# Earlier x prefetch for regions 1 and 2, a new slot for region 1's last tile, a later turn of the "a" matrices, and a reordered vector set-up

A Trainium2 kernel in raw Bass, reviewed for correctness before it was run.

## The reference

~~~python
import numpy as np
import jax
import jax.numpy as jnp
def _softmax(x, axis=-1):
    return jax.nn.softmax(x, axis=axis)
def _gelu(x):
    return jax.nn.gelu(x, approximate=True)
def _silu(x):
    return jax.nn.silu(x)
def _sigmoid(x):
    return jax.nn.sigmoid(x)
def _layernorm(x, axis=-1, eps=1e-05):
    m = jnp.mean(x, axis=axis, keepdims=True)
    v = jnp.var(x, axis=axis, keepdims=True)
    return (x - m) / jnp.sqrt(v + eps)
def _scatter_add(tgt, idx, src, axis=0):
    return tgt.at[idx].add(src)
def _segment_sum(src, seg, n):
    return jax.ops.segment_sum(src, seg, n)
kernel_name = 'mk_conv_seq_d2_conv_nchw16_r2_356d16'
def setup_inputs(seed: int=0):
    np.random.seed(seed)
    _w = jnp.asarray
    def _rec_inputs():
        import jax
        import jax.numpy as jnp
        _gk = jax.random.key(seed)
        x = -7.109e-05 + 0.9999 * jax.random.normal(jax.random.fold_in(_gk, 1), (1, 16, 1024, 1024), jnp.float32)
        return x
    x = _rec_inputs()
    def _L0_conv_setup():
        import jax, jax.numpy as jnp
        import numpy as np
        EPS = 1e-06
        key = jax.random.key(seed)
        k0, k1, k2 = jax.random.split(key, 3)
        B, H, S, MW = (1, 16, 1024, 32)
        x = jax.random.normal(k0, (B, H, S, S), dtype=jnp.float32)
        W1 = jax.random.normal(k1, (1, MW), dtype=jnp.float32)
        b1 = jnp.zeros((MW,), dtype=jnp.float32)
        W2 = jax.random.normal(k2, (MW, H), dtype=jnp.float32) * (1.0 / np.sqrt(MW))
        b2 = jnp.zeros((H,), dtype=jnp.float32)
        c = jnp.float32(0.1)
        L_multiplier = jnp.float32(1.0)
        init_L = jnp.float32(512.0)
        return {'x': x, 'W1': W1, 'b1': b1, 'W2': W2, 'b2': b2, 'c': c, 'L_multiplier': L_multiplier, 'init_L': init_L}
    _L0_conv_all = _L0_conv_setup()
    _L0_conv_in = {k: v for k, v in _L0_conv_all.items() if k in ('W1', 'b1', 'W2', 'b2', 'c', 'L_multiplier', 'init_L')}
    del _L0_conv_all
    def _L1_conv_setup():
        import jax, jax.numpy as jnp
        import numpy as np
        B, N, T, S = (1, 16, 1024, 1024)
        G, I = (1, 2)
        M = N // G
        key = jax.random.key(seed)
        ks = jax.random.split(key, 8)
        return {'inputs': jax.random.normal(ks[0], (B, N, T, S), dtype=jnp.float32), 'qw1': jax.random.normal(ks[1], (B, T, G, I, M), dtype=jnp.float32) * 0.05, 'qw2': jax.random.normal(ks[2], (B, T, G, I, M), dtype=jnp.float32) * 0.05, 'kw1': jax.random.normal(ks[3], (B, S, G, I, M), dtype=jnp.float32) * 0.05, 'kw2': jax.random.normal(ks[4], (B, S, G, I, M), dtype=jnp.float32) * 0.05, 'qdd': jax.random.normal(ks[5], (B, T, G, M), dtype=jnp.float32) * 0.05, 'kdd': jax.random.normal(ks[6], (B, S, G, M), dtype=jnp.float32) * 0.05, 'w': jax.random.normal(ks[7], (G, M, M), dtype=jnp.float32) * 0.02}
    _L1_conv_all = _L1_conv_setup()
    _L1_conv_in = {k: v for k, v in _L1_conv_all.items() if k in ('qw1', 'qw2', 'kw1', 'kw2', 'qdd', 'kdd', 'w')}
    del _L1_conv_all
    return {'x': x, 'L0_conv_W1': _L0_conv_in['W1'], 'L0_conv_b1': _L0_conv_in['b1'], 'L0_conv_W2': _L0_conv_in['W2'], 'L0_conv_b2': _L0_conv_in['b2'], 'L0_conv_c': _L0_conv_in['c'], 'L0_conv_L_multiplier': _L0_conv_in['L_multiplier'], 'L0_conv_init_L': _L0_conv_in['init_L'], 'L1_conv_qw1': _L1_conv_in['qw1'], 'L1_conv_qw2': _L1_conv_in['qw2'], 'L1_conv_kw1': _L1_conv_in['kw1'], 'L1_conv_kw2': _L1_conv_in['kw2'], 'L1_conv_qdd': _L1_conv_in['qdd'], 'L1_conv_kdd': _L1_conv_in['kdd'], 'L1_conv_w': _L1_conv_in['w']}
def reference(x, L0_conv_W1, L0_conv_b1, L0_conv_W2, L0_conv_b2, L0_conv_c, L0_conv_L_multiplier, L0_conv_init_L, L1_conv_qw1, L1_conv_qw2, L1_conv_kw1, L1_conv_kw2, L1_conv_qdd, L1_conv_kdd, L1_conv_w):
    import jax
    import jax.numpy as jnp
    def _L0_conv_ref(x, W1, b1, W2, b2, c, L_multiplier, init_L):
        import jax, jax.numpy as jnp
        import numpy as np
        EPS = 1e-06
        S = x.shape[-1]
        idx = jnp.arange(S)
        rel = jnp.tril(idx[:, None] - idx[None, :]).astype(jnp.float32)
        threshold = jnp.abs(L_multiplier * init_L)
        pos = jnp.maximum(rel.max(axis=-1), threshold)[:, None]
        nd = jnp.log(jnp.abs(c * rel) + 1.0) / (jnp.log(jnp.abs(c * pos) + 1.0) + EPS)
        nd = nd.astype(x.dtype)
        h = jax.nn.relu(nd[..., None] * W1[0] + b1)
        bias = jnp.einsum('qkm,mh->qkh', h, W2) + b2
        return x + bias.transpose(2, 0, 1)[None]
    def _L1_conv_ref(inputs, qw1, qw2, kw1, kw2, qdd, kdd, w):
        import jax, jax.numpy as jnp
        import numpy as np
        B, N, T, S = (1, 16, 1024, 1024)
        G, I = (1, 2)
        M = N // G
        b, n, t, s = inputs.shape
        g, m = (w.shape[0], w.shape[1])
        x = inputs.reshape(b, g, m, t, s)
        wi = w + jnp.eye(m, dtype=w.dtype)
        ret = jnp.einsum('BGMTS,GMN->BGNTS', x, wi)
        hq = jnp.einsum('BGMTS,BTGIM->BGITS', x, qw1)
        ret = ret + jnp.einsum('BGITS,BTGIM->BGMTS', hq, qw2)
        hk = jnp.einsum('BGMTS,BSGIM->BGITS', x, kw1)
        ret = ret + jnp.einsum('BGITS,BSGIM->BGMTS', hk, kw2)
        ret = ret + jnp.einsum('BGMTS,BTGM->BGMTS', x, qdd)
        ret = ret + jnp.einsum('BGMTS,BSGM->BGMTS', x, kdd)
        return ret.reshape(b, n, t, s)
    def _gn(v, G=8, eps=1e-05):
        B_, C_, H_, W_ = v.shape
        g = v.reshape(B_, G, C_ // G, H_, W_)
        m = jnp.mean(g, axis=(2, 3, 4), keepdims=True)
        s = jnp.var(g, axis=(2, 3, 4), keepdims=True)
        return ((g - m) / jnp.sqrt(s + eps)).reshape(v.shape)
    def _ln_c(v, eps=1e-06):
        m = jnp.mean(v, axis=1, keepdims=True)
        s = jnp.var(v, axis=1, keepdims=True)
        return (v - m) / jnp.sqrt(s + eps)
    def _ln_t(v, eps=1e-05):
        m = jnp.mean(v, axis=-1, keepdims=True)
        s = jnp.var(v, axis=-1, keepdims=True)
        return (v - m) / jnp.sqrt(s + eps)
    def _to_tokens(v):
        B_, C_, H_, W_ = v.shape
        return v.reshape(B_, C_, H_ * W_).transpose(0, 2, 1)
    def _from_tokens(t, like):
        B_, C_, H_, W_ = like.shape
        return t.transpose(0, 2, 1).reshape(B_, C_, H_, W_)
    x = _L0_conv_ref(x, L0_conv_W1, L0_conv_b1, L0_conv_W2, L0_conv_b2, L0_conv_c, L0_conv_L_multiplier, L0_conv_init_L)
    x = _L1_conv_ref(x, L1_conv_qw1, L1_conv_qw2, L1_conv_kw1, L1_conv_kw2, L1_conv_qdd, L1_conv_kdd, L1_conv_w)
    return x
_drawn_inputs = setup_inputs
def setup_inputs(seed=0):
    import zlib
    import numpy as np
    out = dict(_drawn_inputs(seed))
    spreads = {'L0_conv_b1': (0.0, 0.1), 'L0_conv_b2': (0.0, 0.1)}
    factors = {'L1_conv_qw1': 4.033, 'L1_conv_qw2': 4.011, 'L1_conv_kw1': 3.98, 'L1_conv_kw2': 3.996}
    for name, (base, spread) in spreads.items():
        noise = np.random.default_rng([zlib.crc32(name.encode()), seed]).standard_normal(out[name].shape)
        drawn = base * np.exp(spread * noise) if base else spread * noise
        out[name] = jnp.asarray(drawn.astype(out[name].dtype))
    for name, factor in factors.items():
        out[name] = (out[name] * factor).astype(out[name].dtype)
    return out
~~~

## The kernel before

This version passed the check below.

~~~python
import concourse.bass as bass
from concourse import mybir
F32 = mybir.dt.float32
ALU = mybir.AluOpType
ACT = mybir.ActivationFunctionType
P = 128
H = 16
S = 1024
W = 128
BLOCKS = S // W
GS = 2
GROUPS = BLOCKS // GS
GP = H * GS
HID = 32
SLOTS = P // HID
ROWS = 8
COLS = ROWS * W
COL_TILES = W // ROWS
BANK = 512
REGION_TILES = (8,) + (15,) * 8
REGIONS = len(REGION_TILES)
FIRST_TILE = [sum(REGION_TILES[:k]) for k in range(REGIONS)]
ALL_TILES = S // ROWS
HALF_TILES = ALL_TILES // 2
HOME_TILES = max(REGION_TILES)
HOMES = 3
STORE_PIECES = {8: (2, 3, 3), 15: (2, 3, 3, 3, 4)}
LAST_STORES = (2, 3, 3, 3, 2, 1, 1)
LOAD_PIECES = {8: (1, 3, 4), 15: (1, 3, 3, 3, 4, 1)}
PORTIONS = (3, 3, 2)
SHARED_PORTIONS = (2, 2)
CHUNK = 32
CHUNK_TILES = CHUNK // ROWS
CHUNKS = S // CHUNK
A_RING = 2
UNIT = 16
UNIT_TILES = UNIT // ROWS
UNITS = S // UNIT
A_UNIT = H * GS * UNIT
RING = 3
SETUP_TILES = 4
TURN_AT = 4
PART = S // 2
TABLE = S + W - 1
DMA = 16
BLOCK_ORDER = (0, 4, 1, 5, 2, 6, 3, 7)
PER_PIECE = BLOCKS * DMA
EPS = 1e-6
SMALL_SCRATCH = 256
def build(nc, x, W1, b1, W2, b2, c, L_mult, init_L, qw1, qw2, kw1, kw2, qdd, kdd, w, out):
    a_mats = nc.dram_tensor("a_mats", (CHUNKS, H, H, CHUNK), F32, kind="Internal").ap()
    b_mats = nc.dram_tensor("b_mats", (BLOCKS, H, H, W), F32, kind="Internal").ap()
    late_scales = nc.dram_tensor("late_scales", (P, PART), F32, kind="Internal").ap()
    from contextlib import ExitStack
    with ExitStack() as ctx:
        def sb(name, shape):
            return ctx.enter_context(nc.sbuf_tensor(name, shape, F32))
        def sem(name):
            return ctx.enter_context(nc.semaphore(name))
        homes = sb("homes", [P, HOMES * HOME_TILES * COLS])
        mats_b = sb("mats_b", [P, GS * H * W])
        mats_in = sb("mats_in", [P, A_RING * H * CHUNK])
        mats_a = sb("mats_a", [P, 2 * A_UNIT])
        own_block = sb("own_block", [P, GS])
        hidden = sb("hidden", [P, RING, COLS])
        log_table = sb("log_table", [P, TABLE])
        row_scale = sb("row_scale", [P, PART])
        w2_blocks = sb("w2_blocks", [P, 2, P // 2])
        w1_col = sb("w1_col", [P, 1])
        b1_col = sb("b1_col", [P, 1])
        b2_col = sb("b2_col", [P, 2])
        relu_b1 = sb("relu_b1", [P, 1])
        zero_col = sb("zero_col", [P, 1])
        slot_col = sb("slot_col", [P, 1])
        c_col = sb("c_col", [P, 1])
        thr_col = sb("thr_col", [P, 3])
        spare_0 = homes[:, (REGION_TILES[0] + 1) * COLS:HOME_TILES * COLS]
        spare_2 = homes[:, (2 * HOME_TILES + REGION_TILES[0]) * COLS:HOMES * HOME_TILES * COLS]
        comp = {"a": spare_2[:, 0:2048], "b": spare_2[:, 2048:4096]}
        term = {"a": spare_0[:, 0:2048], "b": spare_2[:, 4096:6144]}
        turned = term
        first = {"a": spare_2[:, 6144:6400], "b": spare_2[:, 6400:6656]}
        second = {"a": spare_2[:, 6656:6912], "b": spare_2[:, 6912:7168]}
        diag = {"a": spare_0[:, 2048:2176], "b": spare_0[:, 2176:2304]}
        w_eye = spare_0[:, 2304:2560]
        ident = spare_0[:, 2560:2688]
        w2_rows = spare_0[:, 2688:2704]
        scale_late = spare_0[:, 2816:2816 + PART]
        main = ctx.enter_context(nc.psum_tensor("main", [P, 2, COLS], F32))
        bias = ctx.enter_context(nc.psum_tensor("bias", [P, 2, COLS], F32))
        weights_in = {"a": sem("weights_in_a"), "b": sem("weights_in_b")}
        consts_in = sem("consts_in")
        w2_in = sem("w2_in")
        w1_in = sem("w1_in")
        b2_in = sem("b2_in")
        zeroed = sem("zeroed")
        mats_zeroed = sem("mats_zeroed")
        own_made = sem("own_made")
        indices_made = sem("indices_made")
        ident_made = sem("ident_made")
        dve_step = sem("dve_step")
        w2_placed = sem("w2_placed")
        logs_wanted = sem("logs_wanted")
        logs_made = sem("logs_made")
        tables_made = sem("tables_made")
        comp_made = sem("comp_made")
        scales_out = sem("scales_out")
        scales_in = sem("scales_in")
        mats_out = {"a": sem("mats_out_a"), "b": sem("mats_out_b")}
        relu_b1_made = sem("relu_b1_made")
        table_loaded = sem("table_loaded")
        const_bias_made = sem("const_bias_made")
        const_bias_read = sem("const_bias_read")
        x_in = [sem(f"x_in{i}") for i in range(6)]
        a_in = [sem(f"a_in{i}") for i in range(A_RING)]
        unit_ready = sem("unit_ready")
        b_in = sem("b_in")
        nd_ready = sem("nd_ready")
        hidden_ready = sem("hidden_ready")
        hidden_used = sem("hidden_used")
        y_ready = sem("y_ready")
        y_const_ready = sem("y_const_ready")
        main_ready = sem("main_ready")
        main_taken = [sem(f"main_taken{i}") for i in range(2)]
        out_done = [sem(f"out_done{i}") for i in range(len(LAST_STORES))]
        def tile_of(k, T):
            return FIRST_TILE[k] + T
        def groups_of(u):
            return 1 if u < HALF_TILES else 2
        def hidden_index(u, g):
            return u + max(0, u - HALF_TILES) + g
        def hidden_tile(u, g):
            return hidden[:, hidden_index(u, g) % RING, :]
        def turned_tile(part, half):
            return half if part == "b" else 2 + TURN_AT + half
        def b_tile(k, C):
            if k == 0:
                return 2 + C + (2 if C >= TURN_AT else 0)
            return SETUP_TILES + FIRST_TILE[k] + COL_TILES * k + C
        def a_tile(k, T):
            return SETUP_TILES + FIRST_TILE[k] + COL_TILES * (k + 1) + T
        def a_tile_of(u):
            k = max(r for r in range(REGIONS) if FIRST_TILE[r] <= u)
            return a_tile(k, u - FIRST_TILE[k])
        def emptied(i):
            return main_taken[i % 2], i // 2 + 1
        def bias_step(k, T):
            return 1 + T * (COL_TILES + REGION_TILES[k] - 3) // (REGION_TILES[k + 1] - 1)
        def bias_tile_at(k, s):
            if k + 1 < REGIONS:
                for T in range(REGION_TILES[k + 1]):
                    if bias_step(k, T) == s:
                        return T
            return None
        def place_of_row(u):
            k = max(r for r in range(REGIONS) if FIRST_TILE[r] <= u)
            return k, COL_TILES + u - FIRST_TILE[k]
        def place_of_bias(u):
            k = max(r for r in range(REGIONS) if FIRST_TILE[r] <= u)
            return (k - 1, bias_step(k - 1, u - FIRST_TILE[k])) if k else (-1, u)
        def place_of_unit(w):
            return place_of_row((w - 1) * UNIT_TILES - 1) if w >= 2 else (0, COL_TILES - 4)
        def chunk_behind(u):
            if u == 0:
                return A_RING
            v, odd = divmod(u + 2 * CHUNK_TILES + 1, CHUNK_TILES)
            return v if odd == 0 and A_RING < v < CHUNKS else None
        def steps(k):
            return range(COL_TILES + REGION_TILES[k])
        def piece_start(sizes, i):
            return sum(sizes[:i])
        def times(pieces, i, k):
            return sum(i < len(pieces(r)) for r in range(k + 1))
        def store_pieces(k):
            return LAST_STORES if k == REGIONS - 1 else STORE_PIECES[REGION_TILES[k]]
        def load_pieces(k):
            return LOAD_PIECES[REGION_TILES[k]]
        def piece_of(sizes, T):
            return min(i for i in range(len(sizes)) if T < sum(sizes[:i + 1]))
        def x_landed(k, T):
            i = piece_of(load_pieces(k), T)
            return x_in[i], times(load_pieces, i, k) * PER_PIECE
        low_half, high_half, whole = slice(0, P // 2), slice(P // 2, P), slice(0, P)
        def y_slot(k, T):
            return k % HOMES * HOME_TILES + T
        def x_slot(k, T):
            return (y_slot(k, T) + 1) % (HOMES * HOME_TILES)
        def mixed_slot(k, T):
            return (k + 2) % HOMES * HOME_TILES + T
        def y_rows(into, k, T, b):
            at = homes[into, y_slot(k, T) * COLS:y_slot(k, T) * COLS + COLS]
            return at.rearrange("p (j s b) -> p b j s", s=W, b=2)[:, b]
        def x_rows(of, k, T, b):
            at = homes[of, x_slot(k, T) * COLS:x_slot(k, T) * COLS + COLS]
            return at.rearrange("p (j b s) -> p b j s", s=W, b=2)[:, b]
        def mixed_columns(k, C):
            at = homes[:, mixed_slot(k, 0) * COLS:mixed_slot(k, REGION_TILES[k]) * COLS]
            return at.rearrange("p (t s) -> p t s", s=W)[:, :, C * ROWS:(C + 1) * ROWS]
        def column_sums(k, C):
            half = main[:, b_tile(k, C) % 2, :].rearrange("p (s t) -> p t s", s=ROWS)
            return half[:, 0:REGION_TILES[k] * ROWS, :]
        def of_block(tensor, pitch, b, offset, dims):
            start = (b // GS) * GP + b % GS
            return bass.AP(tensor, start * pitch + offset, [[GS * pitch, H]] + dims)
        def home_rows(b, slot, n):
            return of_block(homes, HOMES * HOME_TILES * COLS, b, slot * COLS, [[W, n], [1, W]])
        def store_block(eng, k, i, b):
            T, n = piece_start(store_pieces(k), i), store_pieces(k)[i] * ROWS
            t0 = tile_of(k, T) * ROWS
            return eng.dma_start(out[0, :, t0:t0 + n, b * W:(b + 1) * W], home_rows(b, mixed_slot(k, T), n))
        def is_shared(k, i):
            return k == REGIONS - 1 or i == len(store_pieces(k)) - 1
        def portions_of(k, i):
            return SHARED_PORTIONS if is_shared(k, i) else PORTIONS
        def portion_blocks(k, i, p):
            sizes = portions_of(k, i)
            return BLOCK_ORDER[sum(sizes[:p]):sum(sizes[:p + 1])]
        def portions_at(k, s):
            found = []
            for r, step in ((k - 1, s + REGION_TILES[k - 1] if k else -1), (k, s - COL_TILES)):
                if r < 0:
                    continue
                for i in range(len(store_pieces(r))):
                    p = step - piece_start(store_pieces(r), i + 1)
                    if 0 <= p < len(portions_of(r, i)):
                        found.append((r, i, p))
            return found
        def rank_one(eng, part, i, dst):
            shape = [P, BLOCKS, H, H]
            u = first[part].rearrange("p (b i m) -> p b i m", b=BLOCKS, i=2)[:, :, i, :]
            v = second[part].rearrange("p (b i m) -> p b i m", b=BLOCKS, i=2)[:, :, i, :]
            return eng.tensor_tensor(dst.rearrange("p (b m n) -> p b m n", b=BLOCKS, m=H),
                                     u.unsqueeze(3).to_broadcast(shape), v.unsqueeze(2).to_broadcast(shape), ALU.mult)
        def diagonal(ap, blocks):
            return bass.AP(ap.tensor, ap.offset, [list(ap.ap[0]), [H * H, blocks], [H + 1, H]])
        block = ctx.enter_context(nc.Block())
        @block.sync
        def _(sp):
            def load_compact(part, v1, v2, vd):
                for dst, src in ((first[part], v1), (second[part], v2)):
                    sp.dma_start(dst.rearrange("p (b i) -> p b i", b=BLOCKS),
                                 src.rearrange("o (b p) g i m -> p (o b) (g i m)", p=P)).then_inc(weights_in[part], DMA)
                sp.dma_start(diag[part].rearrange("p (b m) -> p b m", b=BLOCKS),
                             vd.rearrange("o (b p) g m -> p (o b) (g m)", p=P)).then_inc(weights_in[part], DMA)
            def load_x(k, i):
                T, n = piece_start(load_pieces(k), i), load_pieces(k)[i]
                if k >= 1 and T + 1 >= HOME_TILES:
                    sp.wait_ge(out_done[0], times(store_pieces, 0, k - 1) * PER_PIECE)
                elif k >= 2 and T + 1 < REGION_TILES[k - 2]:
                    left = piece_of(store_pieces(k - 2), min(T + n, REGION_TILES[k - 2] - 1))
                    sp.wait_ge(out_done[left], times(store_pieces, left, k - 2) * PER_PIECE)
                t0 = tile_of(k, T) * ROWS
                for b in BLOCK_ORDER:
                    sp.dma_start(home_rows(b, x_slot(k, T), n * ROWS),
                                 x[0, :, t0:t0 + n * ROWS, b * W:(b + 1) * W]).then_inc(x_in[i], DMA)
            def load_mats_a(v):
                if v >= A_RING:
                    sp.wait_ge(unit_ready, (v - A_RING + 1) * (CHUNK // UNIT))
                for g in range(GROUPS):
                    src = bass.AP(a_mats.tensor, v * H * H * CHUNK, [[H * CHUNK, H], [0, GS], [1, H * CHUNK]])
                    sp.dma_start(mats_in[GP * g:GP * (g + 1), v % A_RING * H * CHUNK:(v % A_RING + 1) * H * CHUNK], src)\
                        .then_inc(a_in[v % A_RING], DMA)
            def store_upper(k, i):
                taken, count = emptied(a_tile(k, piece_start(store_pieces(k), i + 1) - 1))
                sp.wait_ge(taken, count)
                for b in BLOCK_ORDER[sum(SHARED_PORTIONS):]:
                    store_block(sp, k, i, b).then_inc(out_done[i], DMA)
            def load_mats_b():
                for b in range(BLOCKS):
                    sp.dma_start(of_block(mats_b, GS * H * W, b, b % GS * W, [[GS * W, H], [1, W]]),
                                 b_mats[b]).then_inc(b_in, DMA)
            def save_mats(part):
                for half in range(2):
                    taken, count = emptied(turned_tile(part, half))
                    sp.wait_ge(taken, count)
                    src = turned[part][:, half * COLS:(half + 1) * COLS]
                    m = slice(half * (H // 2), (half + 1) * (H // 2))
                    if part == "b":
                        dst = b_mats[:, m].rearrange("b m n j -> (m n) b j")
                        src = src.rearrange("p (b j) -> p b j", b=BLOCKS)
                    else:
                        dst = a_mats[:, m].rearrange("v m n e -> (m n) v e")
                        src = src.rearrange("p (v e) -> p v e", e=CHUNK)
                    sp.dma_start(dst, src).then_inc(mats_out[part], DMA)
            load_compact("b", kw1, kw2, kdd)
            load_x(0, 0)
            load_compact("a", qw1, qw2, qdd)
            sp.dma_start(w_eye, w.rearrange("g m n -> g (m n)").partition_broadcast(P)).then_inc(weights_in["a"], DMA)
            load_x(0, 1)
            load_x(0, 2)
            save_mats("b")
            sp.wait_ge(mats_out["b"], 2 * DMA)
            sp.wait_ge(mats_zeroed, 1)
            load_mats_b()
            for i in range(3):
                load_x(1, i)
            save_mats("a")
            load_x(1, 3)
            sp.wait_ge(mats_out["a"], 2 * DMA)
            for v in range(A_RING):
                load_mats_a(v)
            load_x(1, 4)
            sp.wait_ge(tables_made, 3)
            sp.dma_start(late_scales, scale_late).then_inc(scales_out, DMA)
            loaded = [3, 5] + [0] * (REGIONS - 2)
            for k in range(REGIONS):
                while k + 1 < REGIONS and loaded[k + 1] < 5:
                    load_x(k + 1, loaded[k + 1])
                    loaded[k + 1] += 1
                if k == 2:
                    sp.wait_ge(scales_out, DMA)
                    sp.wait_ge(nd_ready, PART // 2 // ROWS)
                    sp.dma_start(row_scale[:, 0:PART // 2], late_scales[:, 0:PART // 2]).then_inc(scales_in, DMA)
                if k == 4:
                    sp.wait_ge(nd_ready, PART // ROWS)
                    sp.dma_start(row_scale[:, PART // 2:], late_scales[:, PART // 2:]).then_inc(scales_in, DMA)
                for T in range(REGION_TILES[k]):
                    v = chunk_behind(tile_of(k, T))
                    if v is not None:
                        load_mats_a(v)
                    if k + 1 < REGIONS and T == min(6, REGION_TILES[k] - 4):
                        load_x(k + 1, 5)
                    if k + 1 < REGIONS and T == REGION_TILES[k] - 2:
                        store_upper(k, len(store_pieces(k)) - 1)
                    if k == REGIONS - 1:
                        for i in range(len(store_pieces(k))):
                            if T == piece_start(store_pieces(k), i + 1) - 1:
                                store_upper(k, i)
                    if k + 2 < REGIONS and T in (7, 10, 13):
                        load_x(k + 2, loaded[k + 2])
                        loaded[k + 2] += 1
            for i in range(len(out_done)):
                sp.wait_ge(out_done[i], times(store_pieces, i, REGIONS - 1) * PER_PIECE)
        @block.gpsimd
        def _(pool):
            nc.gpsimd.iota(log_table[:], pattern=[[1, TABLE]], base=-(W - 1), channel_multiplier=0,
                           allow_small_or_imprecise_dtypes=True).then_inc(indices_made, 1)
            pool.wait_ge(indices_made, 1)
            for q in range(SLOTS):
                nc.gpsimd.iota(slot_col[HID * q:HID * (q + 1), :], pattern=[[1, 1]], base=W * q,
                               channel_multiplier=0, allow_small_or_imprecise_dtypes=True).then_inc(indices_made, 1)
            pool.wait_ge(indices_made, SLOTS + 1)
            nc.gpsimd.memset(ident, 0.0).then_inc(ident_made, 1)
            pool.wait_ge(ident_made, 1)
            nc.gpsimd.affine_select(out=ident, in_=ident, compare_op=ALU.not_equal, fill=1.0, base=0,
                                    pattern=[[-1, P]], channel_multiplier=1).then_inc(ident_made, 1)
            pool.wait_ge(ident_made, 2)
            pool.wait_ge(tables_made, 1)
            pool.wait_ge(logs_made, 2)
            pool.wait_ge(own_made, 1)
            tile_of_hidden = [u for u in range(ALL_TILES) for g in range(groups_of(u))]
            spread = 0
            def spread_unit(w):
                v, half = divmod(w, CHUNK // UNIT)
                pool.wait_ge(a_in[v % A_RING], (v // A_RING + 1) * GROUPS * DMA)
                if w >= 2:
                    pool.wait_ge(main_ready, a_tile_of((w - 1) * UNIT_TILES - 1) + 1)
                rows = mats_in[:, v % A_RING * H * CHUNK:(v % A_RING + 1) * H * CHUNK]\
                    .rearrange("p (n e) -> p n e", n=H)[:, :, half * UNIT:(half + 1) * UNIT]
                nc.gpsimd.tensor_tensor(
                    mats_a[:, w % 2 * A_UNIT:(w % 2 + 1) * A_UNIT].rearrange("p (n b e) -> p n b e", n=H, b=GS),
                    rows.unsqueeze(2).to_broadcast([P, H, GS, UNIT]),
                    bass.AP(own_block, 0, [[GS, P], [0, H], [1, GS], [0, UNIT]]), ALU.mult).then_inc(unit_ready, 1)
            for u in range(ALL_TILES):
                t0 = u * ROWS
                if t0 == W:
                    pool.wait_ge(tables_made, 2)
                if t0 == PART:
                    pool.wait_ge(scales_in, DMA)
                if t0 == PART + PART // 2:
                    pool.wait_ge(scales_in, 2 * DMA)
                for g in range(groups_of(u)):
                    h = hidden_index(u, g)
                    while h >= RING and spread < UNITS and place_of_unit(spread) <= place_of_bias(tile_of_hidden[h - RING]):
                        spread_unit(spread)
                        spread += 1
                    if h >= RING:
                        pool.wait_ge(hidden_used, h - RING + 1)
                    logs = log_table[:, t0 - SLOTS * W * g:t0 - SLOTS * W * g + ROWS]
                    scales = row_scale[:, t0 % PART:t0 % PART + ROWS]
                    nc.gpsimd.tensor_tensor(
                        hidden_tile(u, g).rearrange("p (j s) -> p j s", j=ROWS),
                        bass.AP(logs.tensor, logs.offset, [list(logs.ap[0]), [1, ROWS], [1, W]]),
                        bass.AP(scales.tensor, scales.offset, [list(scales.ap[0]), [1, ROWS], [0, W]]),
                        ALU.mult).then_inc(nd_ready, 1)
            while spread < UNITS:
                spread_unit(spread)
                spread += 1
        @block.scalar
        def _(act):
            act.dma_start(c_col[:], c.partition_broadcast(P)).then_inc(consts_in, DMA)
            act.dma_start(thr_col[:, 0:1], L_mult.partition_broadcast(P)).then_inc(consts_in, DMA)
            act.dma_start(thr_col[:, 1:2], init_L.partition_broadcast(P)).then_inc(consts_in, DMA)
            for col, vector in ((w1_col, W1), (b1_col, b1)):
                act.dma_start(col[:, 0:1], bass.AP(vector.tensor, vector.offset, [[0, SLOTS], [1, HID], [1, 1]]))\
                    .then_inc(w1_in, DMA)
            act.dma_start(w2_rows[:], bass.AP(W2.tensor, W2.offset, [[0, SLOTS], [H, HID], [1, H]])).then_inc(w2_in, DMA)
            for g in range(GROUPS):
                act.dma_start(b2_col[GP * g:GP * (g + 1), 0:1],
                              bass.AP(b2.tensor, b2.offset, [[1, H], [0, GS], [1, 1]])).then_inc(b2_in, DMA)
            act.wait_ge(zeroed, 1)
            nc.scalar.activation(relu_b1[:], zero_col[:], ACT.Ln, bias=1.0).then_inc(table_loaded, 1)
            act.wait_ge(logs_wanted, 1)
            nc.scalar.activation(row_scale[:, 0:W], row_scale[:, 0:W], ACT.Ln, bias=1.0, scale=c_col[:, 0:1])\
                .then_inc(logs_made, 1)
            act.wait_ge(logs_wanted, 2)
            nc.scalar.activation(log_table[:], log_table[:], ACT.Ln, bias=1.0, scale=c_col[:, 0:1]).then_inc(logs_made, 1)
            for part in (row_scale[:, W:], scale_late):
                nc.scalar.activation(part, part, ACT.Ln, bias=1.0, scale=c_col[:, 0:1]).then_inc(logs_made, 1)
            act.wait_ge(w1_in, 2 * DMA)
            act.wait_ge(table_loaded, 1)
            nc.scalar.activation(relu_b1[:], b1_col[:], ACT.Relu).then_inc(relu_b1_made, 1)
            nc.scalar.activation(mats_b[:], zero_col[:].to_broadcast([P, GS * H * W]), ACT.Copy)\
                .then_inc(mats_zeroed, 1)
            def make_hidden(u):
                for g in range(groups_of(u)):
                    act.wait_ge(nd_ready, hidden_index(u, g) + 1)
                    nc.scalar.activation(hidden_tile(u, g), hidden_tile(u, g), ACT.Relu, bias=b1_col[:, 0:1])\
                        .then_inc(hidden_ready, 1)
            def add_const_bias(k, T):
                if groups_of(tile_of(k, T)) == 2:
                    return
                landed, count = x_landed(k, T)
                act.wait_ge(landed, count)
                if tile_of(k, T):
                    act.wait_ge(y_const_ready, tile_of(k, T))
                for b in range(2):
                    add = nc.scalar.activation(y_rows(high_half, k, T, b), x_rows(high_half, k, T, b),
                                               ACT.Identity, bias=b2_col[high_half, 1:2])
                add.then_inc(y_const_ready, 1)
            def take_turned(part):
                for half in range(2):
                    i = turned_tile(part, half)
                    act.wait_ge(main_ready, i + 1)
                    nc.scalar.activation(turned[part][:, half * COLS:(half + 1) * COLS], main[:, i % 2, :], ACT.Copy)\
                        .then_inc(main_taken[i % 2], 1)
            def take_b(k, C):
                if k == 1 and C == 0:
                    act.wait_ge(mats_out["a"], 2 * DMA)
                    act.wait_ge(scales_out, DMA)
                act.wait_ge(main_ready, b_tile(k, C) + 1)
                nc.scalar.activation(mixed_columns(k, C), column_sums(k, C), ACT.Copy)\
                    .then_inc(main_taken[b_tile(k, C) % 2], 1)
            for T in range(REGION_TILES[0]):
                make_hidden(tile_of(0, T))
                if T == 0:
                    act.wait_ge(const_bias_read, 1)
                add_const_bias(0, T)
                if T == 2:
                    take_turned("b")
            for k in range(REGIONS):
                if k + 1 < REGIONS:
                    make_hidden(tile_of(k + 1, 0))
                for s in steps(k):
                    for r, i, p in portions_at(k, s):
                        if p == 0:
                            taken, count = emptied(a_tile(r, piece_start(store_pieces(r), i + 1) - 1))
                            act.wait_ge(taken, count)
                        for b in portion_blocks(r, i, p):
                            store_block(act, r, i, b).then_inc(out_done[i], DMA)
                    if s == TURN_AT and k == 0:
                        take_turned("a")
                    if s < COL_TILES and (k == 0 or s % 2 == 0):
                        take_b(k, s)
                    T = bias_tile_at(k, s)
                    if T is not None:
                        if T + 1 < REGION_TILES[k + 1]:
                            make_hidden(tile_of(k + 1, T + 1))
                        add_const_bias(k + 1, T)
            r = REGIONS - 1
            for i in range(len(store_pieces(r))):
                for p in range(len(portions_of(r, i))):
                    if piece_start(store_pieces(REGIONS - 1), i + 1) + p >= REGION_TILES[REGIONS - 1]:
                        if p == 0:
                            taken, count = emptied(a_tile(REGIONS - 1, piece_start(store_pieces(REGIONS - 1), i + 1) - 1))
                            act.wait_ge(taken, count)
                        for b in portion_blocks(r, i, p):
                            store_block(act, REGIONS - 1, i, b).then_inc(out_done[i], DMA)
        @block.vector
        def _(dve):
            counted = [0]
            def step(instruction):
                counted[0] += 1
                instruction.then_inc(dve_step, 1)
                dve.wait_ge(dve_step, counted[0])
            def absolute(ap):
                return dve.scalar_tensor_tensor(out=ap, in0=ap, scalar=-1.0, in1=ap, op0=ALU.mult, op1=ALU.max)
            dve.memset(zero_col[:], 0.0).then_inc(zeroed, 1)
            dve.memset(w2_blocks[:], 0.0).then_inc(zeroed, 1)
            dve.wait_ge(consts_in, 3 * DMA)
            step(absolute(c_col[:]))
            step(dve.tensor_tensor(thr_col[:, 2:3], thr_col[:, 0:1], thr_col[:, 1:2], ALU.mult))
            step(absolute(thr_col[:, 2:3]))
            dve.wait_ge(indices_made, SLOTS + 1)
            dve.tensor_scalar(row_scale[:, 0:W], log_table[:, W - 1:2 * W - 1], thr_col[:, 2:3], None, ALU.max)\
               .then_inc(logs_wanted, 1)
            step(dve.tensor_scalar(row_scale[:, W:], log_table[:, 2 * W - 1:W - 1 + PART], thr_col[:, 2:3], None, ALU.max))
            step(dve.tensor_scalar(scale_late, log_table[:, W - 1 + PART:], thr_col[:, 2:3], None, ALU.max))
            dve.tensor_scalar(log_table[:], log_table[:], slot_col[:, 0:1], 0.0, ALU.subtract, ALU.max)\
               .then_inc(logs_wanted, 1)
            def compact(part):
                dve.wait_ge(weights_in[part], DMA * (3 + (part == "a")))
                if part == "a":
                    eye = diagonal(w_eye, 1)
                    step(dve.tensor_scalar(eye, eye, 1.0, None, ALU.add))
                rank_one(dve, part, 0, comp[part])
                step(rank_one(dve, part, 1, term[part]))
                step(dve.tensor_tensor(comp[part], comp[part], term[part], ALU.add))
                if part == "a":
                    blocks = comp[part].rearrange("p (b f) -> p b f", b=BLOCKS)
                    step(dve.tensor_tensor(blocks, blocks, w_eye.unsqueeze(1).to_broadcast([P, BLOCKS, H * H]), ALU.add))
                on = diagonal(comp[part], BLOCKS)
                dve.tensor_tensor(on, on, diag[part].rearrange("p (b m) -> p b m", b=BLOCKS), ALU.add)\
                   .then_inc(comp_made, 1)
            def invert(scales):
                step(dve.tensor_scalar(scales, scales, EPS, None, ALU.add))
                step(dve.reciprocal(scales, scales))
                dve.tensor_scalar(scales, scales, w1_col[:, 0:1], None, ALU.mult).then_inc(tables_made, 1)
            dve.wait_ge(logs_made, 1)
            dve.wait_ge(w1_in, 2 * DMA)
            invert(row_scale[:, 0:W])
            dve.wait_ge(ident_made, 2)
            dve.tensor_reduce(own_block[:], ident.rearrange("p (q b) -> p b q", b=GS), mybir.AxisListType.X, ALU.add)\
               .then_inc(own_made, 1)
            dve.wait_ge(w2_in, DMA)
            dve.wait_ge(zeroed, 2)
            for q in range(SLOTS):
                at = q // GS * GP + q % GS
                rows_q = w2_rows[HID * q:HID * (q + 1), :]
                dve.tensor_copy(bass.AP(w2_blocks, HID * q * P + at, [[P, HID], [P // 2, 2], [GS, H]]),
                                rows_q.unsqueeze(1).to_broadcast([HID, 2, H])).then_inc(w2_placed, 1)
            compact("b")
            dve.wait_ge(b2_in, GROUPS * DMA)
            step(dve.tensor_copy(b2_col[:, 1:2], b2_col[:, 0:1]))
            dve.wait_ge(const_bias_made, 1)
            dve.tensor_tensor(b2_col[P // 2:, 1:2], b2_col[P // 2:, 0:1], bias[P // 2:, 1, 0:1], ALU.add)\
               .then_inc(const_bias_read, 1)
            dve.wait_ge(const_bias_read, 1)
            def take_b(k, C):
                if k == 1 and C == 1:
                    dve.wait_ge(mats_out["a"], 2 * DMA)
                    dve.wait_ge(scales_out, DMA)
                dve.wait_ge(main_ready, b_tile(k, C) + 1)
                dve.tensor_copy(mixed_columns(k, C), column_sums(k, C)).then_inc(main_taken[b_tile(k, C) % 2], 1)
            def finish_tile(k, T):
                if T == 0:
                    for C in range(COL_TILES - 2, COL_TILES):
                        taken, count = emptied(b_tile(k, C))
                        dve.wait_ge(taken, count)
                i = a_tile(k, T)
                dve.wait_ge(main_ready, i + 1)
                at = homes[:, mixed_slot(k, T) * COLS:mixed_slot(k, T + 1) * COLS]
                dve.tensor_tensor(at, main[:, i % 2, :], at, ALU.add).then_inc(main_taken[i % 2], 1)
            def falling(u, b, first_partition, partitions):
                return bass.AP(bias, first_partition * 2 * COLS + u % 2 * COLS + b * BANK + W - 1,
                               [[2 * COLS, partitions], [W, ROWS // 2], [-1, W]])
            def add_bias(k, T):
                u = tile_of(k, T)
                landed, count = x_landed(k, T)
                dve.wait_ge(landed, count)
                if u:
                    dve.wait_ge(y_ready, u)
                if u == HALF_TILES:
                    dve.wait_ge(y_const_ready, HALF_TILES)
                dve.wait_ge(hidden_used, hidden_index(u, groups_of(u) - 1) + 1)
                both = groups_of(u) == 2
                rows = whole if both else low_half
                for b in range(2):
                    add = dve.scalar_tensor_tensor(
                        out=y_rows(rows, k, T, b), in0=falling(u, b, 0 if both else b * (P // 2), P if both else P // 2),
                        scalar=b2_col[rows, 0:1], in1=x_rows(rows, k, T, b), op0=ALU.add, op1=ALU.add)
                add.then_inc(y_ready, 1)
            for T in range(REGION_TILES[0]):
                add_bias(0, T)
            compact("a")
            dve.wait_ge(logs_made, 4)
            for k in range(REGIONS):
                for s in steps(k):
                    if s >= COL_TILES:
                        finish_tile(k, s - COL_TILES)
                    elif k and not (s % 2 == 0):
                        take_b(k, s)
                    T = bias_tile_at(k, s)
                    if T is not None:
                        add_bias(k + 1, T)
                    if k == 0 and T == 1:
                        invert(row_scale[:, W:])
                    if k == 0 and T == 3:
                        invert(scale_late)
        @block.tensor
        def _(pe):
            def transposes(part):
                pe.wait_ge(comp_made, 1 + (part == "a"))
                for half in range(2):
                    i = turned_tile(part, half)
                    if i >= 2:
                        taken, count = emptied(i - 2)
                        pe.wait_ge(taken, count)
                    for b in range(BLOCKS):
                        at = (2 * b + half) * P
                        mm = pe.transpose(main[:, i % 2, b * P:(b + 1) * P], comp[part][:, at:at + P], ident)
                    mm.then_inc(main_ready, 1)
            pe.wait_ge(ident_made, 2)
            pe.wait_ge(w2_placed, SLOTS)
            pe.wait_ge(relu_b1_made, 1)
            pe.matmul(bias[high_half, 1, 0:1], w2_blocks[:, 1, :], relu_b1[:, 0:1], start=True, stop=True)\
              .then_inc(const_bias_made, 1)
            pe.wait_ge(const_bias_read, 1)
            def of_group(g):
                return slice(GP * g, GP * (g + 1))
            def staggered(j, g):
                return (j + (ROWS // 2) * (g % 2)) % ROWS
            def a_weights(g, w, row):
                pitch = 2 * A_UNIT
                return bass.AP(mats_a, GP * g * pitch + w % 2 * A_UNIT + row, [[pitch, GP], [UNIT, GP]])
            def b_weights(g, col):
                return bass.AP(mats_b, GP * g * GP * W + col, [[GP * W, GP], [W, GP]])
            def y_row(k, T, g, j):
                at = y_slot(k, T) * COLS + j // 2 * 2 * W
                return homes[of_group(g), at:at + 2 * W].rearrange("p (s b) -> p s b", b=2)[:, :, j % 2]
            def y_column(k, g, col):
                rows = homes[of_group(g), y_slot(k, 0) * COLS:y_slot(k, REGION_TILES[k]) * COLS]
                return rows.rearrange("p (j s b) -> p j s b", s=W, b=2)[:, :, col, :]
            def a_rows(k, T):
                i = a_tile(k, T)
                w, part = divmod(tile_of(k, T), UNIT_TILES)
                pe.wait_ge(unit_ready, w + 1)
                taken, count = emptied(i - 2)
                pe.wait_ge(taken, count)
                for n in range(ROWS):
                    for g in range(GROUPS):
                        j = staggered(n, g)
                        mm = pe.matmul(main[of_group(g), i % 2, j * W:(j + 1) * W], a_weights(g, w, part * ROWS + j),
                                       y_row(k, T, g, j), start=True, stop=True)
                mm.then_inc(main_ready, 1)
            def b_columns(k, C):
                i = b_tile(k, C)
                taken, count = emptied(i - 2)
                pe.wait_ge(taken, count)
                for n in range(ROWS):
                    for g in range(GROUPS):
                        j = staggered(n, g)
                        mm = pe.matmul(main[of_group(g), i % 2, j * W:j * W + REGION_TILES[k] * ROWS],
                                       b_weights(g, C * ROWS + j), y_column(k, g, C * ROWS + j), start=True, stop=True)
                mm.then_inc(main_ready, 1)
            def bias_tile(u):
                if u >= 2:
                    pe.wait_ge(y_ready, u - 1)
                groups = groups_of(u)
                pe.wait_ge(hidden_ready, hidden_index(u, groups - 1) + 1)
                for b in range(2):
                    for g in range(groups):
                        into = low_half if (g if groups == 2 else b) == 0 else high_half
                        rows = hidden_tile(u, g).rearrange("p (j b s) -> p b j s", s=W, b=2)[:, b]
                        mm = pe.matmul(bias[into, u % 2, b * BANK:(b + 1) * BANK], w2_blocks[:, g, :], rows,
                                       start=True, stop=True)
                        if b == 1:
                            mm.then_inc(hidden_used, 1)
            for T in range(REGION_TILES[0]):
                if T == 2:
                    transposes("b")
                bias_tile(tile_of(0, T))
            for k in range(REGIONS):
                pe.wait_ge(y_ready, tile_of(k, REGION_TILES[k]))
                if FIRST_TILE[k] < HALF_TILES:
                    pe.wait_ge(y_const_ready, min(HALF_TILES, tile_of(k, REGION_TILES[k])))
                if k == 0:
                    pe.wait_ge(b_in, PER_PIECE)
                for s in steps(k):
                    if k == 0 and s == TURN_AT:
                        transposes("a")
                    if s < COL_TILES:
                        b_columns(k, s)
                    else:
                        a_rows(k, s - COL_TILES)
                    T = bias_tile_at(k, s)
                    if T is not None:
                        bias_tile(tile_of(k + 1, T))
_INS = ["x", "L0_conv_W1", "L0_conv_b1", "L0_conv_W2", "L0_conv_b2", "L0_conv_c", "L0_conv_L_multiplier",
        "L0_conv_init_L", "L1_conv_qw1", "L1_conv_qw2", "L1_conv_kw1", "L1_conv_kw2", "L1_conv_qdd", "L1_conv_kdd",
        "L1_conv_w"]
def kernel(**inputs):
    import numpy as np
    import concourse.bacc as bacc
    from concourse.bass_utils import run_bass_kernel_spmd
    nc = bacc.Bacc("TRN2", target_bir_lowering=False, num_devices=1, dynamic_dma_scratch_size=SMALL_SCRATCH)
    arrays, args = {}, []
    for name in _INS:
        a = np.ascontiguousarray(inputs[name])
        if a.ndim < 2 and a.size == 1:
            a = a.reshape(1, 1)
        arrays[f"in_{name}"] = a
        args.append(nc.dram_tensor(f"in_{name}", a.shape, mybir.dt.from_np(a.dtype), kind="ExternalInput").ap())
    result = nc.dram_tensor("out_mixed", (1, H, S, S), F32, kind="ExternalOutput").ap()
    build(nc, *args, result)
    r = run_bass_kernel_spmd(nc, [arrays], core_ids=[0])
    return r.results[0]["out_mixed"]
~~~

## The change

The change removes stalls from the start of the pipeline by issuing x loads sooner. Region 1's last x tile moves to the unused slot 14 of home 0, so it need not wait for region 0's first store. Region 2's pieces 3 and 4 are loaded as soon as the set-up scratch under them is dead. The "a" transposes move from column step 4 to step 6, and the vector engine finishes the constant bias before compacting the "b" weights.

~~~diff
--- before.py
+++ after.py
@@ -38,9 +38,9 @@
 UNITS = S // UNIT
 A_UNIT = H * GS * UNIT
 RING = 3
 SETUP_TILES = 4
-TURN_AT = 4
+TURN_AT = 6
 PART = S // 2
 TABLE = S + W - 1
 DMA = 16
 BLOCK_ORDER = (0, 4, 1, 5, 2, 6, 3, 7)
@@ -183,8 +183,10 @@
         low_half, high_half, whole = slice(0, P // 2), slice(P // 2, P), slice(0, P)
         def y_slot(k, T):
             return k % HOMES * HOME_TILES + T
         def x_slot(k, T):
+            if k == 1 and T == REGION_TILES[1] - 1:
+                return HOME_TILES - 1
             return (y_slot(k, T) + 1) % (HOMES * HOME_TILES)
         def mixed_slot(k, T):
             return (k + 2) % HOMES * HOME_TILES + T
         def y_rows(into, k, T, b):
@@ -243,9 +245,9 @@
                 sp.dma_start(diag[part].rearrange("p (b m) -> p b m", b=BLOCKS),
                              vd.rearrange("o (b p) g m -> p (o b) (g m)", p=P)).then_inc(weights_in[part], DMA)
             def load_x(k, i):
                 T, n = piece_start(load_pieces(k), i), load_pieces(k)[i]
-                if k >= 1 and T + 1 >= HOME_TILES:
+                if k >= 2 and T + 1 >= HOME_TILES:
                     sp.wait_ge(out_done[0], times(store_pieces, 0, k - 1) * PER_PIECE)
                 elif k >= 2 and T + 1 < REGION_TILES[k - 2]:
                     left = piece_of(store_pieces(k - 2), min(T + n, REGION_TILES[k - 2] - 1))
                     sp.wait_ge(out_done[left], times(store_pieces, left, k - 2) * PER_PIECE)
@@ -287,27 +289,30 @@
             load_compact("a", qw1, qw2, qdd)
             sp.dma_start(w_eye, w.rearrange("g m n -> g (m n)").partition_broadcast(P)).then_inc(weights_in["a"], DMA)
             load_x(0, 1)
             load_x(0, 2)
+            load_x(1, 0)
             save_mats("b")
+            load_x(1, 1)
             sp.wait_ge(mats_out["b"], 2 * DMA)
             sp.wait_ge(mats_zeroed, 1)
             load_mats_b()
-            for i in range(3):
-                load_x(1, i)
+            load_x(1, 2)
             save_mats("a")
             load_x(1, 3)
             sp.wait_ge(mats_out["a"], 2 * DMA)
             for v in range(A_RING):
                 load_mats_a(v)
             load_x(1, 4)
             sp.wait_ge(tables_made, 3)
             sp.dma_start(late_scales, scale_late).then_inc(scales_out, DMA)
-            loaded = [3, 5] + [0] * (REGIONS - 2)
+            load_x(1, 5)
+            load_x(2, 3)
+            load_x(2, 4)
+            order = {k: [0, 1, 2, 3, 4] if k > 2 else [0, 1, 2] for k in range(2, REGIONS)}
             for k in range(REGIONS):
-                while k + 1 < REGIONS and loaded[k + 1] < 5:
-                    load_x(k + 1, loaded[k + 1])
-                    loaded[k + 1] += 1
+                while 2 <= k + 1 < REGIONS and order[k + 1]:
+                    load_x(k + 1, order[k + 1].pop(0))
                 if k == 2:
                     sp.wait_ge(scales_out, DMA)
                     sp.wait_ge(nd_ready, PART // 2 // ROWS)
                     sp.dma_start(row_scale[:, 0:PART // 2], late_scales[:, 0:PART // 2]).then_inc(scales_in, DMA)
@@ -317,19 +322,18 @@
                 for T in range(REGION_TILES[k]):
                     v = chunk_behind(tile_of(k, T))
                     if v is not None:
                         load_mats_a(v)
-                    if k + 1 < REGIONS and T == min(6, REGION_TILES[k] - 4):
+                    if 1 <= k < REGIONS - 1 and T == 6:
                         load_x(k + 1, 5)
                     if k + 1 < REGIONS and T == REGION_TILES[k] - 2:
                         store_upper(k, len(store_pieces(k)) - 1)
                     if k == REGIONS - 1:
                         for i in range(len(store_pieces(k))):
                             if T == piece_start(store_pieces(k), i + 1) - 1:
                                 store_upper(k, i)
                     if k + 2 < REGIONS and T in (7, 10, 13):
-                        load_x(k + 2, loaded[k + 2])
-                        loaded[k + 2] += 1
+                        load_x(k + 2, order[k + 2].pop(0))
             for i in range(len(out_done)):
                 sp.wait_ge(out_done[i], times(store_pieces, i, REGIONS - 1) * PER_PIECE)
         @block.gpsimd
         def _(pool):
@@ -528,14 +532,14 @@
                 at = q // GS * GP + q % GS
                 rows_q = w2_rows[HID * q:HID * (q + 1), :]
                 dve.tensor_copy(bass.AP(w2_blocks, HID * q * P + at, [[P, HID], [P // 2, 2], [GS, H]]),
                                 rows_q.unsqueeze(1).to_broadcast([HID, 2, H])).then_inc(w2_placed, 1)
-            compact("b")
             dve.wait_ge(b2_in, GROUPS * DMA)
             step(dve.tensor_copy(b2_col[:, 1:2], b2_col[:, 0:1]))
             dve.wait_ge(const_bias_made, 1)
             dve.tensor_tensor(b2_col[P // 2:, 1:2], b2_col[P // 2:, 0:1], bias[P // 2:, 1, 0:1], ALU.add)\
                .then_inc(const_bias_read, 1)
+            compact("b")
             dve.wait_ge(const_bias_read, 1)
             def take_b(k, C):
                 if k == 1 and C == 1:
                     dve.wait_ge(mats_out["a"], 2 * DMA)
~~~

## The check

The check is the build for the chip, then a run in the instruction-level simulator with its race detector on. The run must end, and the outputs must be finite and agree with the reference within bounds. The ways it can end:

A. it passes
B. a data race: two accesses to the same memory (SBUF, PSUM or DRAM) that nothing orders, a PSUM bank conflict among them
C. a semaphore race: a wait that different increments can meet, or an increment or clear that is not ordered with a wait and can change what the wait sees
D. deadlock or hang: instructions wait on each other for ever, whether the build finds the cycle, the simulator stops, or the run times out
E. NaN or inf turns up in an output or on the way
F. wrong values: finite, but they differ from the reference by more than the check allows
G. a read of memory that was never written or still holds another tile's data, or an access out of bounds
H. the build refuses the kernel: no space, an operand or instruction that the hardware rules do not allow, or a check of the builder such as low-precision accumulation
I. the chip stops the program with an error

## The review, before the run

**Shared load semaphores (least trusted).** `load_x(k, i)` increments `x_in[i]` for every region, and `x_landed(1, 7..13)` waits for 128 on `x_in[3]` or `x_in[4]`.
- SP now issues `load_x(2, 3)` and `load_x(2, 4)` soon after `load_x(1, 3)` and `load_x(1, 4)`. The only wait after `load_x(1, 4)` is `tables_made` 3. DVE gives that after `add_bias(1, 3)`, which of region 1's pieces proves only those on `x_in[0]` and `x_in[1]`.
- So both regions' pieces can be in flight on one semaphore. `load_x(1, 0)` likewise follows `load_x(0, 0)` on `x_in[0]` with no wait between them.
- The Trainium skill's DMA page warns that two in-flight DMAs sharing a semaphore can satisfy a wait early on silicon.
- The passing version has the same shape. `load_x(1, 2)` follows `load_x(0, 2)` on `x_in[2]`. Its predecessors (`main_taken`, `mats_out["b"]`, `mats_zeroed`) prove `x_in[0]` and `x_in[1]`, through ACT at T = 2.
- The new pairs also share the SP queue and have equal sizes and engine spread, so the earlier piece should count first. The old overlap was looser in time, so risk remains.

**Slot 14.** `x_slot(1, 14)` is now 14, columns 14336–15359.
- `spare_0` starts at column 9216, and its last user, `scale_late`, ends at 9216 + 3328 = 12544. The slot is unused during set-up.
- Piece 5 is one tile, so its DMA does not run on into slot 15.
- The next writer is `mixed_columns(1, C)`. PE starts region 1's columns only after `y_ready` 23 and `y_const_ready` 23, so both readers of the slot have finished. Safe.

**Slot 30, formerly region 1's last x tile.** The dropped wait protected `mixed(0, 0)`. The next writer is y(2, 0), behind `x_landed(2, 0)`. `load_x(2, 0)` still waits for `out_done[0]`, which covers slots 30 and 31. Safe.

**Early region 2 pieces.** Piece 3 covers slots 38–40 and piece 4 covers 41–44, over `comp`, `term["b"]`, `first` and `second`.
- SP has already waited for `mats_out["a"]` and `mats_out["b"]`.
- `save_mats` waits for `main_taken`, hence for PE's transposes, hence for `comp_made`. Every scratch reader is finished.
- Region 0's mixed data uses 30–37 only, so the missing wait for T ≥ 7 is right.

**TURN_AT = 6.** The "a" halves become main tiles 8 and 9. `b_tile(0, 5)` is 7 and `b_tile(0, 6)` is 10, so numbering has no gap. `emptied(8)` and `emptied(9)` each need count 5: even tiles 0, 2, 4, 6, 8 and odd tiles 1, 3, 5, 7, 9. PE and ACT both act at `s == TURN_AT` before column 6. Safe.

**Progress.** SP blocks in `save_mats("a")` until ACT's step 6. Through step 5 ACT needs region 1 tiles 0–3, pieces 0 and 1, already issued. Piece 3 is first needed at step 11, piece 4 at 16 and piece 5 at 22. `tables_made` 3 comes after DVE's step 5, which needs nothing later in SP's program. No cycle.

**Load lists.** `order[2]` is [0, 1, 2]: one pop at k = 0, T = 7, and two at the start of k = 1. Pieces 3 and 4 are explicit, and piece 5 loads at k = 1, T = 6. Later regions pop three, then two, then load piece 5. Every piece loads exactly once, and no pop meets an empty list.

**Vector order.** `const_bias_made` needs `w2_placed`, `relu_b1_made` and `ident_made`, none of which needs `compact("b")`. PE reaches the "b" transposes after `bias_tile(1)`, and DVE produces `comp_made` without needing those transposes. The PSUM bank of the constant bias is still guarded by `const_bias_read`. Safe.

**Values.** No arithmetic, shape or dtype changes, and every x tile is still read through `x_slot`. No new uninitialised read appears.

Chances: A 0.64, B 0.05, C 0.22, D 0.03, E 0.01, F 0.02, G 0.02, H 0.01, I 0.00.
Forecast: A.

## The result

The version failed with a semaphore race.

~~~text
SemaphoreRace: SP (I-83) increments semaphore 125:x_in0 from 128 to 144 and is not ordered after Activation (I-1393)'s wait for it >= 128, which can be met by SP (I-55) (incremented it to 16), SP (I-56) (incremented it to 32), SP (I-57) (incremented it to 48), SP (I-58) (incremented it to 64), SP (I-59) (incremented it to 80), SP (I-60) (incremented it to 96), SP (I-61) (incremented it to 112), SP (I-62) (incremented it to 128) and also by SP (I-56) (incremented it to 32), SP (I-57) (incremented it to 48), SP (I-58) (incremented it to 64), SP (I-59) (incremented it to 80), SP (I-60) (incremented it to 96), SP (I-61) (incremented it to 112), SP (I-62) (incremented it to 128) and this update: on hardware the wait may pass after either.
~~~

## The repair

A later version passed the same check. Against the failing version:

~~~diff
--- before.py
+++ after.py
@@ -111,7 +111,7 @@
         table_loaded = sem("table_loaded")
         const_bias_made = sem("const_bias_made")
         const_bias_read = sem("const_bias_read")
-        x_in = [sem(f"x_in{i}") for i in range(6)]
+        x_in = [[sem(f"x_in{parity}_{i}") for i in range(6)] for parity in range(2)]
         a_in = [sem(f"a_in{i}") for i in range(A_RING)]
         unit_ready = sem("unit_ready")
         b_in = sem("b_in")
@@ -179,7 +179,7 @@
             return min(i for i in range(len(sizes)) if T < sum(sizes[:i + 1]))
         def x_landed(k, T):
             i = piece_of(load_pieces(k), T)
-            return x_in[i], times(load_pieces, i, k) * PER_PIECE
+            return x_in[k % 2][i], sum(i < len(load_pieces(r)) for r in range(k % 2, k + 1, 2)) * PER_PIECE
         low_half, high_half, whole = slice(0, P // 2), slice(P // 2, P), slice(0, P)
         def y_slot(k, T):
             return k % HOMES * HOME_TILES + T
@@ -254,7 +254,7 @@
                 t0 = tile_of(k, T) * ROWS
                 for b in BLOCK_ORDER:
                     sp.dma_start(home_rows(b, x_slot(k, T), n * ROWS),
-                                 x[0, :, t0:t0 + n * ROWS, b * W:(b + 1) * W]).then_inc(x_in[i], DMA)
+                                 x[0, :, t0:t0 + n * ROWS, b * W:(b + 1) * W]).then_inc(x_in[k % 2][i], DMA)
             def load_mats_a(v):
                 if v >= A_RING:
                     sp.wait_ge(unit_ready, (v - A_RING + 1) * (CHUNK // UNIT))
~~~

## Why

**The fault.** The change issues `load_x(1, 0)` directly after `load_x(0, 2)`, ahead of `save_mats("b")`. Both `load_x(0, 0)` and `load_x(1, 0)` end in `.then_inc(x_in[i], DMA)` with i = 0.

SP executes no wait before that point. `load_compact` and the `w_eye` load have none. In `load_x(1, 0)`, T + 1 is 1 and k is 1, so neither wait branch is taken.

**The tool's numbers.** I-55 to I-62 are the eight blocks of `load_x(0, 0)`, which take the semaphore to 128. Then come three DMAs of `load_compact("a", ...)` (63–65), `w_eye` (66), `load_x(0, 1)` (67–74) and `load_x(0, 2)` (75–82). I-83 is therefore the first block of `load_x(1, 0)`, the step from 128 to 144.

The Activation wait for 128 on `x_in[0]` can only be `add_const_bias(0, 0)`, since region 1 waits for 256. Seven of the first eight DMAs plus I-83 also make 128. The wait could then pass while one block of region 0's first tile is still missing.

**Why the earlier version was ordered on this semaphore.** There, `load_x(1, 0)` came after `save_mats("b")`. That helper waits for `main_taken`, which ACT raises in `take_turned("b")` at T = 2, after its wait for 128 on `x_in[0]`. So all eight increments had been seen before region 1 could add any. `load_x(1, 1)` still sits behind that wait.

**Further pairs.** `load_x(2, 3)` and `load_x(2, 4)` share `x_in[3]` and `x_in[4]` with region 1's pieces. `mats_out["a"]` belongs to DMAs issued before `load_x(1, 3)`. `tables_made` 3 follows `add_bias(1, 3)`, which needs only pieces 0 and 1. No SP wait found here closes these pairs either. The tool printed one race, on `x_in[0]`, so this is reading, not run.

**The repair.** All three of its changed lines are needed.
- `x_in` becomes two sets of six semaphores.
- `load_x` increments `x_in[k % 2][i]`.
- `x_landed` counts only regions of the same parity, so region 2 piece 0 waits for 256 and region 2 piece 3 for 128.

Region 1 can no longer meet a wait meant for region 0, nor region 2 one meant for region 1. Regions that still share a semaphore are at least two apart. Where regions two apart both have the piece, the later load first waits on `out_done` of the earlier region (for piece 5, of the region after it as well), whose stores come after the x waits. This cures the ambiguity and keeps the early prefetch.

`TURN_AT = 6`, the new `x_slot` case, the `k >= 2` condition and the moved `compact("b")` play no part in the reported race, and the repair leaves them alone. Moving only `load_x(1, 0)` back behind `save_mats("b")` would address the reported pair but not `x_in[3]` and `x_in[4]` (not run).

**Not settled.** In the passing version `load_x(1, 2)` also followed `load_x(0, 2)` on `x_in[2]` without being ordered after ACT's wait there. A likely reason it was accepted is that SP waited in between for `mats_out["b"]`, whose DMAs were issued later on the same queue. No output shows the checker's rule.

## On a chip

It could do harm: the Trainium skill's DMA page says each participating engine adds its own increment, so two DMAs in flight on one semaphore can pass a wait before the first has fully landed, and it reports stale partitions seen on trn2. ACT or the vector engine would then add the bias to x values not yet loaded in region 0's first tile. Some twenty DMAs lie between the two loads, and nothing shown tells how often one engine would lag that far.

## The review in hindsight

The review named the cause, "`load_x(1, 0)` likewise follows `load_x(0, 0)` on `x_in[0]` with no wait between them", and gave C 0.22, yet forecast A.

Two steps turned it. The first was "The passing version has the same shape." That equated the new `x_in[0]` pair with the old `x_in[2]` pair, although the review itself listed SP waits between the old pair and none between the new one. The old pair had `main_taken`, `mats_out["b"]` and `mats_zeroed` between its loads, with `mats_out["b"]` raised by DMAs issued after `load_x(0, 2)`. The new pair has no SP wait at all. The nearer comparison was the old `x_in[0]` pair, which `save_mats("b")` ordered through `take_turned("b")`; the diff moves the load out from behind that wait.

The second was "so the earlier piece should count first". Equal sizes and one queue do not order completions across sixteen engines, as the page the review itself cited explains. The review noted that risk remained, but let a likely order outweigh the lack of a proven one.

## What to carry to other kernels

When a load is moved earlier, list the waits it used to stand behind and ask what each one proved about the semaphore the load increments. Before trusting a wait on part of a cumulative count, check that the earlier group's increments are all known to have landed before the next group's DMA is issued; sharing a queue is not by itself such proof. To keep several groups in flight, give each its own semaphore, for instance by parity where groups two apart are already ordered by other waits, and recount the waits. Before leaning on a similar pattern in a passing version, compare the waits between its two members.
